# A change to a kernel

A Trainium2 kernel in Tile. Each change is traced through the code before it is run; then its result is given, and at the end why.

## The inputs

From the reference program:

~~~python
kernel_name = 'mk_adj_resnorm_d4_adj_512_bc7d25'
~~~

The reference program's inputs, by name, type and shape:

~~~text
x: float32 [128, 128, 512]
adj: float32 [128, 128, 128]
L0_gnn_kernel: float32 [512, 512]
L0_gnn_bias: float32 [512]
L1_gnn_W_qk: float32 [128, 512]
L1_gnn_W_v: float32 [512, 512]
L2_gnn_W: float32 [512, 1024]
L3_gnn_W: float32 [512, 512]
L3_gnn_b: float32 [512]
~~~

## The kernel

This version passes the check below.

~~~python
from contextlib import ExitStack, contextmanager
import numpy as np
import concourse.bass as bass
import concourse.tile as tile
from concourse import mybir
from concourse.masks import make_identity
from concourse._compat import with_exitstack
FP = mybir.dt.float32
AF = mybir.ActivationFunctionType
ALU = mybir.AluOpType
AX = mybir.AxisListType
P = 128
G = 4
F = 512
C = F // P
H = F // 2
ATT = 64
LN_EPS = 1e-5
DEG_EPS = 1e-6
B11, T1, B21, B22, T2, T3, T4 = range(7)
class Ref:
    def __init__(self, tile_, steps, idx, quads):
        self.tile, self.steps, self.idx, self.quads = tile_, steps, idx, quads
    def __getitem__(self, key):
        k = key if isinstance(key, tuple) else (key,)
        quads = self.quads
        if k[0] != slice(None):
            start, stop, _ = k[0].indices(P)
            quads = range(start // 32, (stop + 31) // 32)
        return Ref(self.tile, self.steps + (lambda v: v[key],), self.idx[k[1:]], quads)
    def rearrange(self, pattern, **sizes):
        left, right = (s.split()[1:] for s in pattern.replace("(", " ( ").replace(")", " ) ").split("->"))
        groups, names, inside = [], [], False
        for s in left:
            if s in "()":
                inside = s == "("
                if inside:
                    groups.append([])
            else:
                if not inside:
                    groups.append([])
                groups[-1].append(s)
        dims = {}
        for g, n in zip(groups, self.idx.shape):
            known = [sizes[s] for s in g if s in sizes]
            for s in g:
                dims[s] = sizes.get(s, n // int(np.prod(known, dtype=int)))
        names = [s for g in groups for s in g]
        order = [s for s in right if s not in "()"]
        idx = self.idx.reshape([dims[s] for s in names]).transpose([names.index(s) for s in order])
        shape, inside = [], False
        for s in right:
            if s == "(":
                inside, size = True, 1
            elif s == ")":
                inside = False
                shape.append(size)
            elif inside:
                size *= dims[s]
            else:
                shape.append(dims[s])
        return Ref(self.tile, self.steps + (lambda v: v.rearrange(pattern, **sizes),), idx.reshape(shape), self.quads)
    def to_broadcast(self, shape):
        return Ref(self.tile, self.steps + (lambda v: v.to_broadcast(shape),),
                   np.broadcast_to(self.idx, shape[1:]), self.quads)
    def real(self):
        v = self.tile.real()
        for s in self.steps:
            v = s(v)
        return v
    def blocks(self):
        return [(q, b) for b in np.unique(self.idx // 32).tolist() for q in self.quads]
class Planned:
    def __init__(self, pool, shape, dtype, kw):
        self.args = pool, shape, dtype, kw
        self.value, self.ops, self.writer, self.readers = None, [], {}, {}
    def real(self):
        if self.value is None:
            pool, shape, dtype, kw = self.args
            self.value = pool.tile(shape, dtype, **kw)
        return self.value
class Op:
    def __init__(self, engine):
        self.engine, self.dur, self.lat, self.calls, self.preds, self.succs = engine, 0, 0, [], set(), []
        self.last, self.start, self.end = float("inf"), None, None
class Plan:
    ENGINES = ("tensor", "vector", "scalar", "gpsimd", "sync")
    HOP = 200
    def __init__(self, nc, est):
        self.nc, self.est, self.ops, self.tags, self.group = nc, est, [], {}, None
        for e in self.ENGINES:
            setattr(self, e, Recorder(self, e))
    def tile(self, pool, shape, tag, name, bufs):
        t = Planned(pool, shape, FP, dict(tag=tag, name=name, bufs=bufs))
        self.tags.setdefault((id(pool), tag, bufs), []).append(t)
        return Ref(t, (), np.arange(int(np.prod(shape[1:]))).reshape(shape[1:]), range(P // 32))
    @contextmanager
    def unit(self):
        self.group = Op("tensor")
        yield
        self.close()
    def close(self):
        op, self.group = self.group, None
        self.ops.append(op)
    def record(self, engine, method, args, kw):
        op = self.group if self.group is not None and engine == "tensor" else Op(engine)
        op.calls.append((method, args, kw))
        dur, op.lat = self.est(engine, method, args, kw)
        op.dur += dur
        out = kw.get("out", args[0] if args else None)
        outs = [v for v in (out, kw.get("accum_out")) if isinstance(v, Ref)]
        ins = [v for k, v in list(enumerate(args)) + list(kw.items())
               if isinstance(v, Ref) and v is not out and k != "accum_out"]
        for v in ins:
            self.touch(op, v, False)
        for v in outs:
            self.touch(op, v, True)
        op.preds.discard(op)
        if op is not self.group:
            self.ops.append(op)
    def touch(self, op, ref, write):
        t = ref.tile
        if not t.ops or t.ops[-1] is not op:
            t.ops.append(op)
        for b in ref.blocks():
            w = t.writer.get(b)
            if w is not None:
                op.preds.add(w)
            if write:
                op.preds.update(t.readers.pop(b, ()))
                t.writer[b] = op
            else:
                t.readers.setdefault(b, set()).add(op)
    def schedule(self):
        number = {op: i for i, op in enumerate(self.ops)}
        for (_, tag, bufs), tiles in self.tags.items():
            used = []
            for t in sorted((t for t in tiles if t.ops), key=lambda t: number[t.ops[0]]):
                if len(used) == bufs:
                    old = used.pop(min(range(bufs), key=lambda i: number[used[i].ops[-1]]))
                    assert number[old.ops[-1]] < number[t.ops[0]], (tag, bufs)
                    t.ops[0].preds.update(old.ops)
                used.append(t)
        now = 0
        for op in self.ops:
            assert all(number[p] < number[op] for p in op.preds)
            for p in op.preds:
                p.succs.append(op)
            if op.engine == "tensor":
                op.last = now
                now += op.dur
        for op in reversed(self.ops):
            due = min([s.last - self.hop(op, s) for s in op.succs], default=now)
            op.last = min(op.last, due - op.dur)
        queue = {e: [] for e in self.ENGINES}
        waiting = {op: len(op.preds) for op in self.ops}
        free = dict.fromkeys(self.ENGINES, 0)
        pe = [op for op in self.ops if op.engine == "tensor"]
        for op in self.ops:
            if not op.preds:
                queue[op.engine].append((0, number[op], op))
        done = []
        while len(done) < len(self.ops):
            best = None
            for e in self.ENGINES:
                q = queue[e]
                if e == "tensor":
                    q = [c for c in q if c[2] is pe[0]]
                if not q:
                    continue
                at = max(free[e], min(c[0] for c in q))
                pick = min((c for c in q if c[0] <= at), key=lambda c: (c[2].last, c[1]))
                for c in q:
                    if at < c[0] < at + pick[2].dur and c[2].last < at + pick[2].dur and c[2].last < pick[2].last:
                        pick, at = c, c[0]
                if best is None or at < best[0]:
                    best = at, e, pick
            at, e, pick = best
            queue[e].remove(pick)
            op = pick[2]
            op.start, op.end = at, at + op.dur
            free[e] = op.end
            if e == "tensor":
                pe.pop(0)
            done.append(op)
            for s in op.succs:
                waiting[s] -= 1
                if not waiting[s]:
                    queue[s.engine].append((max(p.end + self.hop(p, s) for p in s.preds), number[s], s))
        return done
    def hop(self, p, s):
        return p.lat if p.engine == s.engine and p.engine != "sync" else p.lat + self.HOP
    def emit(self):
        for op in self.schedule():
            for method, args, kw in op.calls:
                getattr(getattr(self.nc, op.engine), method)(
                    *[v.real() if isinstance(v, Ref) else v for v in args],
                    **{k: v.real() if isinstance(v, Ref) else v for k, v in kw.items()})
class Recorder:
    def __init__(self, plan, engine):
        self.plan, self.engine = plan, engine
    def __getattr__(self, method):
        return lambda *args, **kw: self.plan.record(self.engine, method, args, kw)
class Pool:
    def __init__(self, plan, pool, bufs):
        self.plan, self.pool, self.bufs = plan, pool, bufs
    def tile(self, shape, dtype, tag, name, bufs=None):
        return self.plan.tile(self.pool, shape, tag, name, bufs or self.bufs)
def estimate(engine, method, args, kw):
    out = args[0]
    n = out.idx.size if isinstance(out, Ref) else 0
    if engine == "tensor":
        return (max(109, 0.85 * n) if method == "transpose" else 2 * max(100, 0.833 * n + 2.5)), 100
    if engine == "sync":
        return 450, 5000
    if method == "dma_start":
        return 450, 8000
    if engine == "scalar":
        return (380 if method == "activation" else 160) + 0.83 * n, 0
    if engine == "gpsimd":
        if ALU.pow in args:
            return 400 + 150 * n, 0
        return 200 + 2.09 * n, 0
    if method in ("bn_stats", "tensor_reduce"):
        n = args[1].idx.size
    return 160 + 1.04 * n, 0
@with_exitstack
def kernel_body(
    ctx: ExitStack,
    tc: tile.TileContext,
    x: bass.AP,
    adj: bass.AP,
    w0: bass.AP,
    b0: bass.AP,
    wqkT: bass.AP,
    wvT: bass.AP,
    w2T: bass.AP,
    w3: bass.AP,
    b3: bass.AP,
    out: bass.AP,
):
    nc = Plan(tc.nc, estimate)
    B = x.shape[0]
    NT = B // G
    const = Pool(nc, ctx.enter_context(tc.tile_pool(name="const", bufs=1)), 1)
    xp = Pool(nc, ctx.enter_context(tc.tile_pool(name="xp", bufs=4)), 4)
    ap = Pool(nc, ctx.enter_context(tc.tile_pool(name="ap", bufs=2)), 2)
    tp = Pool(nc, ctx.enter_context(tc.tile_pool(name="tp", bufs=4)), 4)
    sp = Pool(nc, ctx.enter_context(tc.tile_pool(name="sp", bufs=4)), 4)
    ps_b = Pool(nc, ctx.enter_context(tc.tile_pool(name="ps_b", bufs=5, space=bass.MemoryType.PSUM)), 5)
    ps_t = Pool(nc, ctx.enter_context(tc.tile_pool(name="ps_t", bufs=3, space=bass.MemoryType.PSUM)), 3)
    ctx.enter_context(tc.manual_schedule())
    st = {}
    def load(t):
        a = ap.tile([P, G, P], FP, tag="adj", name=f"adj_{t}", bufs=2)
        nc.sync.dma_start(a, adj[t * G:(t + 1) * G].rearrange("g n m -> n g m"))
        xi = xp.tile([P, G, F], FP, tag="x", name=f"x_{t}")
        nc.sync.dma_start(xi, x[t * G:(t + 1) * G].rearrange("g n f -> n g f"))
        st["adj", t], st["x", t] = a, xi
    load(0)
    def weight(src, name, queue):
        w = const.tile([P, 7, 2, H], FP, tag=name, name=name)
        for h in range(2):
            s = src[h * H:(h + 1) * H, :].rearrange("(c p) (j m) -> j p c m", p=P, j=2)
            for j in range(2):
                queue.dma_start(w[:, 2 * h + j], s[j])
        return w
    def weight_sums(w, eng):
        eng.tensor_tensor(w[:, T3], w[:, B22], w[:, T1], ALU.subtract)
        eng.tensor_tensor(w[:, T1], w[:, T1], w[:, B11], ALU.subtract)
        eng.tensor_tensor(w[:, T2], w[:, B22], w[:, T1], ALU.subtract)
        eng.tensor_tensor(w[:, T4], w[:, B21], w[:, T2], ALU.subtract)
    def broadcast_row(src, name, queue):
        r = const.tile([P, F], FP, tag=name, name=name)
        queue.dma_start(r, bass.AP(tensor=src.tensor, offset=src.offset, ap=[[0, P], [1, F]]))
        return r
    ident = const.tile([P, P], FP, tag="ident", name="ident")
    make_identity(tc.nc, ident.real())
    nhalf = const.tile([P, G], FP, tag="nhalf", name="nhalf")
    nc.vector.memset(nhalf, -0.5)
    w0_sb = weight(w0, "w0_sb", nc.scalar)
    b0_sb = broadcast_row(b0, "b0_sb", nc.scalar)
    wqk_sb = const.tile([P, C, 2 * ATT], FP, tag="wqk_sb", name="wqk_sb")
    nc.sync.dma_start(wqk_sb, wqkT.rearrange("(c p) m -> p c m", p=P))
    wv_sb = weight(wvT, "wv_sb", nc.sync)
    load(1)
    w2x_sb = weight(w2T[0:F, :], "w2x_sb", nc.sync)
    w2a_sb = weight(w2T[F:2 * F, :], "w2a_sb", nc.sync)
    w3_sb = weight(w3, "w3_sb", nc.sync)
    b3_sb = broadcast_row(b3, "b3_sb", nc.sync)
    def per_graph(v):
        return v[:, :, None].to_broadcast([P, G, P])
    def prep_rows(t):
        a = st["adj", t]
        deg = sp.tile([P, G], FP, tag="deg", name=f"deg_{t}")
        nc.vector.tensor_reduce(deg, a, AX.X, ALU.add)
        dh = sp.tile([P, G], FP, tag="dh", name=f"dh_{t}")
        nc.vector.tensor_scalar(dh, deg, 1.0, None, ALU.add)
        d = sp.tile([P, G], FP, tag="d", name=f"d_{t}")
        nc.gpsimd.tensor_tensor(d, dh, nhalf, ALU.pow)
        dm = sp.tile([P, G], FP, tag="dm", name=f"dm_{t}")
        nc.vector.tensor_scalar(dm, deg, DEG_EPS, None, ALU.max)
        rdeg = sp.tile([P, G], FP, tag="rdeg", name=f"rdeg_{t}")
        nc.vector.reciprocal(rdeg, dm)
        ar = ap.tile([P, G, P], FP, tag="ar", name=f"ar_{t}", bufs=1)
        nc.vector.tensor_tensor(ar, a, per_graph(rdeg), ALU.mult)
        an = ap.tile([P, G, P], FP, tag="an", name=f"an_{t}", bufs=1)
        nc.vector.tensor_tensor(an, a, ident[:, None, :].to_broadcast([P, G, P]), ALU.add)
        nc.vector.tensor_tensor(an, an, per_graph(d), ALU.mult)
        st["ar", t], st["an", t], st["d", t], st["dm", t] = ar, an, d, dm
    def prep_transpose(t):
        ar, an, d = st.pop(("ar", t)), st.pop(("an", t)), st["d", t]
        p_n = ps_t.tile([P, G, P], FP, tag="pt", name=f"p_an_{t}")
        with nc.unit():
            for g in range(G):
                nc.tensor.transpose(p_n[:, g, :], an[:, g, :], ident)
        anT = ap.tile([P, G, P], FP, tag="anT", name=f"anT_{t}", bufs=3)
        nc.vector.tensor_tensor(anT, p_n, per_graph(d), ALU.mult)
        p_r = ps_t.tile([P, G, P], FP, tag="pt", name=f"p_ar_{t}")
        with nc.unit():
            for g in range(G):
                nc.tensor.transpose(p_r[:, g, :], ar[:, g, :], ident)
        arT = ap.tile([P, G, P], FP, tag="arT", name=f"arT_{t}", bufs=2)
        nc.scalar.copy(arT, p_r)
        st["arT", t], st["anT", t] = arT, anT
    def left(name, t):
        st[name, t] = tp.tile([P, G, C, P], FP, tag="left", name=f"{name}_{t}")
    def aggregate(name, t, g, aT):
        xin = st["x", t]
        p = ps_t.tile([P, C, P], FP, tag="pt", name=f"p_{name}_{t}_{g}")
        with nc.unit():
            for c in range(C):
                nc.tensor.matmul(p[:, c, :], xin[:, g, c * P:(c + 1) * P], aT[:, g, :], start=True, stop=True)
        nc.scalar.copy(st[name, t][:, g], p)
    def transpose_x(name, t, g):
        xin = st["x", t]
        p = ps_t.tile([P, C, P], FP, tag="pt", name=f"p_{name}_{t}_{g}")
        with nc.unit():
            for c in range(C):
                nc.tensor.transpose(p[:, c, :], xin[:, g, c * P:(c + 1) * P], ident)
        nc.scalar.copy(st[name, t][:, g], p)
    def left_sums(name, t, eng=nc.gpsimd):
        a = st[name, t].rearrange("p (q r) (h c) n -> p q r h c n", r=2, h=2)
        a11, a12, a21, a22 = a[:, :, 0, 0], a[:, :, 0, 1], a[:, :, 1, 0], a[:, :, 1, 1]
        s1, s2, s3, s4 = (tp.tile([P, 2, 2, P], FP, tag=f"s{i}", name=f"{name}s{i}_{t}", bufs=3) for i in (1, 2, 3, 4))
        eng.tensor_tensor(s1, a21, a22, ALU.add)
        eng.tensor_tensor(s2, s1, a11, ALU.subtract)
        eng.tensor_tensor(s3, a11, a21, ALU.subtract)
        eng.tensor_tensor(s4, a12, s2, ALU.subtract)
        st[name, t] = {B11: a11, B21: a12, B22: s4, T4: a22, T1: s1, T2: s2, T3: s3}
    tails = []
    def finish_tails():
        while tails:
            tails.pop(0)()
    def project(name, t, parts, first, c11, fin, hooks=None, after=lambda: None, early=True):
        hooks = hooks or {}
        def region():
            return ps_b.tile([P, 2, H], FP, tag="pb", name=f"p_{name}_{t}")
        def product(p, k, fresh):
            with nc.unit():
                for q in range(2):
                    for i, (left_, w) in enumerate(parts):
                        for c in range(2):
                            nc.tensor.matmul(p[:, q, :], left_[k][:, q, c, :], w[:, k, c, :],
                                             start=(fresh and q == 0 and i == 0 and c == 0),
                                             stop=(i == len(parts) - 1 and c == 1), skip_group_check=True)
            for f in hooks.get(k, ()):
                f()
        def block(tag):
            return tp.tile([P, 2, H], FP, tag=tag, name=f"{tag}_{name}_{t}", bufs=2)
        g, q, v = region(), None, None
        product(g, B11, True)
        sa, sb = first(g, block)
        finish_tails()
        if early:
            product(g, B21, False)
            c11(g, block)
        q = region()
        product(q, T1, True)
        u5 = block("u5")
        nc.vector.tensor_tensor(u5, q, sb, ALU.add)
        if not early:
            product(g, B21, False)
            c11(g, block)
        v = region()
        product(v, T2, True)
        u2 = block("u2")
        nc.vector.tensor_tensor(u2, v, sb, ALU.add)
        product(q, B22, False)
        nc.vector.tensor_tensor(u2, q, u2, ALU.add)
        fin(0, 1, u2)
        norm_stats(name, t, 0)
        product(v, T3, False)
        nc.vector.tensor_tensor(u5, v, u5, ALU.add)
        fin(1, 1, u5)
        def tail():
            product(v, T4, False)
            nc.vector.tensor_tensor(sa, v, sa, ALU.add)
            fin(1, 0, sa)
            norm_stats(name, t, 1)
            after()
        tails.append(tail)
    def half(z, r, h):
        return z.rearrange("p (q r) f -> p q r f", r=2)[:, :, r, h * H:(h + 1) * H]
    def copy_first(p, block):
        s = block("s")
        nc.scalar.copy(s, p)
        return s, s
    def norm_stats(name, t, r):
        z = st["x", t]
        mv = sp.tile([P, 2, 2], FP, tag="mv", name=f"mv{name}_{t}_{r}")
        for q in range(2):
            s = sp.tile([P, 6], FP, tag="bn", name=f"bn{name}_{t}_{r}_{q}")
            nc.vector.bn_stats(s, z[:, 2 * q + r, :])
            nc.vector.bn_aggr(mv[:, q, :], s)
        rstd = sp.tile([P, 2], FP, tag="rstd", name=f"rstd{name}_{t}_{r}")
        mr = sp.tile([P, 2], FP, tag="mr", name=f"mr{name}_{t}_{r}")
        nmr = sp.tile([P, 2], FP, tag="nmr", name=f"nmr{name}_{t}_{r}")
        nc.gpsimd.tensor_scalar(rstd, mv[:, :, 1], LN_EPS, None, ALU.add)
        nc.gpsimd.tensor_tensor(rstd, rstd, nhalf[:, 0:2], ALU.pow)
        nc.gpsimd.tensor_tensor(mr, mv[:, :, 0], rstd, ALU.mult)
        nc.scalar.mul(nmr, mr, -1.0)
        for q in range(2):
            zg = z[:, 2 * q + r, :]
            nc.scalar.activation(zg, zg, AF.Identity, bias=nmr[:, q:q + 1], scale=rstd[:, q:q + 1])
    def l0_agg(t, eng=nc.gpsimd):
        left("agg0", t)
        for g in range(G):
            aggregate("agg0", t, g, st["anT", t])
        left_sums("agg0", t, eng)
    def relu_add(t):
        def fin(r, h, blk):
            z = half(st["x", t], r, h)
            nc.vector.scalar_tensor_tensor(z, blk, 0.0, z, ALU.max, ALU.add)
        return fin
    def bias(h):
        return b0_sb[:, None, h * H:(h + 1) * H].to_broadcast([P, 2, H])
    def l0_out(t, hooks=None):
        fin = relu_add(t)
        def first(p, block):
            sa, sb = copy_first(p, block)[0], block("sb")
            nc.gpsimd.tensor_tensor(sb, sa, bias(1), ALU.add)
            nc.gpsimd.tensor_tensor(sa, sa, bias(0), ALU.add)
            return sa, sb
        def c11(p, block):
            c = block("sb")
            nc.vector.tensor_tensor(c, p, bias(0), ALU.add)
            fin(0, 0, c)
        project("o0", t, [(st.pop(("agg0", t)), w0_sb)], first, c11, fin, hooks)
    def l1_xT(t):
        left("xT1", t)
        for g in (0, 2, 1, 3):
            transpose_x("xT1", t, g)
    def l1_qk(t):
        xT = st.pop(("x1T", t))
        p = ps_t.tile([P, G, 2 * ATT], FP, tag="pt", name=f"p_qk_{t}")
        with nc.unit():
            for g in range(G):
                for c in range(C):
                    nc.tensor.matmul(p[:, g, :], xT[:, g, c, :], wqk_sb[:, c, :], start=(c == 0), stop=(c == C - 1))
        kd = tp.tile([P, G, ATT + 1], FP, tag="kd", name=f"kd_{t}", bufs=1)
        nc.scalar.copy(kd[:, :, 0:ATT], p[:, :, ATT:2 * ATT])
        nc.scalar.copy(kd[:, :, ATT], st["d", t])
        qs = tp.tile([P, G, ATT], FP, tag="qs", name=f"qs_{t}", bufs=1)
        nc.scalar.mul(qs, p[:, :, 0:ATT], 1.0 / ATT ** 0.5)
        st["qk", t] = qs, kd
    def l1_scores(t):
        qs, kd = st.pop(("qk", t))
        d, dm = st["d", t], st["dm", t]
        p = ps_t.tile([P, G, ATT + 1], FP, tag="pt", name=f"p_sc_{t}")
        with nc.unit():
            for g in range(G):
                nc.tensor.matmul(p[:, g, :], st["arT", t][:, g, :], kd[:, g, :], start=True, stop=True)
        w = sp.tile([P, G], FP, tag="w", name=f"w_{t}")
        scr = tp.tile([P, G, ATT], FP, tag="scr", name=f"scr_{t}", bufs=1)
        nc.vector.tensor_tensor(scr, p[:, :, 0:ATT], qs, ALU.mult)
        nc.vector.tensor_reduce(w, scr, AX.X, ALU.add)
        nc.vector.tensor_tensor(w, w, dm, ALU.mult)
        rs = sp.tile([P, G], FP, tag="rs", name=f"rs_{t}")
        nc.vector.tensor_tensor(rs, p[:, :, ATT], dm, ALU.mult)
        nc.vector.tensor_tensor(rs, rs, d, ALU.add)
        nc.vector.tensor_tensor(rs, rs, d, ALU.mult)
        st["w", t], st["rs", t] = w, rs
    def l1_softmax(t):
        p = ps_t.tile([P, P], FP, tag="pt", name=f"p_w_{t}")
        nc.tensor.transpose(p[:G, :], st.pop(("w", t)), ident)
        mx = sp.tile([G, 1], FP, tag="mx", name=f"mx_{t}")
        nc.vector.tensor_reduce(mx, p[:G, :], AX.X, ALU.max)
        nmx = sp.tile([G, 1], FP, tag="nmx", name=f"nmx_{t}")
        nc.vector.tensor_scalar(nmx, mx, -1.0, None, ALU.mult)
        e = sp.tile([G, P], FP, tag="e", name=f"e_{t}", bufs=2)
        ssum = sp.tile([G, 1], FP, tag="ssum", name=f"ssum_{t}")
        nc.scalar.activation(e, p[:G, :], AF.Exp, bias=nmx, scale=1.0, accum_out=ssum)
        rsum = sp.tile([G, 1], FP, tag="rsum", name=f"rsum_{t}")
        nc.vector.reciprocal(rsum, ssum)
        nc.vector.tensor_scalar(e, e, rsum, None, ALU.mult)
        st["e", t] = e
    def l1_weights(t):
        p = ps_t.tile([P, P], FP, tag="pt", name=f"p_ws_{t}")
        nc.tensor.transpose(p[:, :G], st.pop(("e", t)), ident[:G, :G])
        ws = sp.tile([P, G], FP, tag="ws", name=f"ws_{t}")
        nc.vector.tensor_copy(ws, p[:, :G])
        st["ws", t] = ws
    def l1_out(t, hooks=None):
        z = st["x", t]
        def fin(r, h, blk):
            for q in range(2):
                g = 2 * q + r
                zg = z[:, g, h * H:(h + 1) * H]
                nc.vector.scalar_tensor_tensor(zg, blk[:, q, :], st["ws", t][:, g:g + 1], zg, ALU.mult, ALU.add)
        project("v", t, [(st.pop(("xT1", t)), wv_sb)], copy_first, lambda p, b: fin(0, 0, p), fin, hooks,
                early=False)
    def l2_in(t):
        left("xT2", t)
        left("agg2", t)
        for g in (0, 2, 1, 3):
            transpose_x("xT2", t, g)
        left_sums("xT2", t)
        for g in (0, 2, 1, 3):
            aggregate("agg2", t, g, st["arT", t])
        left_sums("agg2", t)
    def l2_out(t, hooks=None):
        fin = relu_add(t)
        project("o2", t, [(st.pop(("xT2", t)), w2x_sb), (st.pop(("agg2", t)), w2a_sb)],
                copy_first, lambda p, b: fin(0, 0, p), fin, hooks)
    def l3_agg(t):
        left("agg3", t)
        for g in (0, 2, 1, 3):
            aggregate("agg3", t, g, st["anT", t])
        left_sums("agg3", t)
    def l3_bias(t):
        z = st["x", t]
        for g in range(G):
            nc.vector.scalar_tensor_tensor(z[:, g, :], b3_sb, st["rs", t][:, g:g + 1], z[:, g, :],
                                           ALU.mult, ALU.add)
    def l3_out(t, hooks=None):
        def fin(r, h, blk):
            z = half(st["x", t], r, h)
            nc.vector.tensor_tensor(z, blk, z, ALU.add)
        project("o3", t, [(st.pop(("agg3", t)), w3_sb)], copy_first, lambda p, b: fin(0, 0, p), fin, hooks,
                after=lambda: store(t))
    def store(t):
        nc.sync.dma_start(out[t * G:(t + 1) * G].rearrange("g n f -> n g f"), st["x", t])
        for k in [k for k in st if k[1] == t]:
            del st[k]
    prep_rows(0)
    prep_transpose(0)
    weight_sums(w0_sb, nc.gpsimd)
    l0_agg(0, nc.vector)
    for t in range(NT + 1):
        a, b = t < NT, t >= 1
        more = t + 1 < NT
        u = t - 1
        if more:
            if b:
                load(t + 1)
            prep_rows(t + 1)
        def scores_in():
            l1_xT(t)
            st["x1T", t] = st["xT1", t]
            left_sums("xT1", t)
        if a:
            l0_out(t)
        if not b:
            weight_sums(wv_sb, nc.vector)
            for w in (w2x_sb, w2a_sb, w3_sb):
                weight_sums(w, nc.gpsimd)
        if a and b:
            l2_out(u, {B21: [lambda: prep_transpose(t + 1)] if more else [], T2: [scores_in], B22: [lambda: l1_qk(t)], T3: [lambda: l1_scores(t)],
                       T4: [lambda: l1_softmax(t)]})
        elif b:
            l2_out(u)
        else:
            finish_tails()
            scores_in()
            l1_qk(t)
            l1_scores(t)
            l1_softmax(t)
            prep_transpose(t + 1)
        if more:
            l0_agg(t + 1)
        finish_tails()
        if a:
            l1_out(t, {T1: [lambda: l1_weights(t)], T3: [lambda: l3_agg(u)] if b else []})
        elif b:
            l3_agg(u)
        if b:
            l3_bias(u)
            l3_out(u)
        else:
            finish_tails()
        if a:
            l2_in(t)
    finish_tails()
    nc.emit()
def kernel(**inputs):
    import numpy as np
    import concourse.bacc as bacc
    from concourse.bass_utils import run_bass_kernel_spmd
    layouts = [
        ("x", lambda v: v),
        ("adj", lambda v: v),
        ("L0_gnn_kernel", lambda v: v),
        ("L0_gnn_bias", lambda v: v),
        ("L1_gnn_W_qk", lambda v: v.T),
        ("L1_gnn_W_v", lambda v: v.T),
        ("L2_gnn_W", lambda v: v.T),
        ("L3_gnn_W", lambda v: v),
        ("L3_gnn_b", lambda v: v),
    ]
    nc = bacc.Bacc("TRN2", target_bir_lowering=False, num_devices=1)
    arrays, args = {}, []
    for name, lay in layouts:
        a = np.ascontiguousarray(lay(np.asarray(inputs[name])))
        arrays[f"in_{name}_dram"] = a
        args.append(nc.dram_tensor(f"in_{name}_dram", a.shape, mybir.dt.from_np(a.dtype), kind="ExternalInput").ap())
    shape = inputs["x"].shape
    args.append(nc.dram_tensor("out_0_dram", shape, FP, kind="ExternalOutput").ap())
    with tile.TileContext(nc) as tc:
        kernel_body(tc, *args)
    r = run_bass_kernel_spmd(nc, [arrays], core_ids=[0])
    return r.results[0]["out_0_dram"]
~~~

## The check

Each version is built for the chip and then run in the instruction-level simulator with its race detector on. The run must end, and the outputs must be finite and agree with the reference within bounds. A version can fail by a data race, a semaphore race, a deadlock, NaN or inf, wrong values, a read of memory that it has not written, or a refusal by the build. The simulator fills memory that was never written with NaN and refuses most reads of bytes that still belong to an earlier tile. Tile gives a tile its slot at its first write; tiles of one tag take their slots in the order in which the code first writes them, while other ready work may be reordered; a deadlock over slots is found when the kernel is built. The race detector takes semaphore waits and drains, with what follows from them, as order. Queue order serves between TensorE's matmuls and transposes, except in the row-tile case below; on another engine it does not order a compute instruction's write after an earlier compute instruction's read, whatever the distance. It also counts as data races, when nothing orders them, two engines on one PSUM bank and 32-partition quadrant, reads included; two matmuls from different row tiles of one tiling mode into one bank and quadrant; and two Pool instructions in which different Q7 cores both read or both write the same 16 partitions, the cores being counted from each operand's start partition. A wait on an engine's compute instruction covers its earlier compute instructions. Most reads of SBUF or PSUM bytes last written under another tensor's name are refused, padding included.

## Change 1, to the kernel above

~~~diff
--- before.py
+++ after.py
@@ -10,6 +10,8 @@
 ALU = mybir.AluOpType
 AX = mybir.AxisListType
 P = 128
+K = 32
+Q = P // K
 G = 4
 F = 512
 C = F // P
@@ -70,6 +72,13 @@
         return v
     def blocks(self):
         return [(q, b) for b in np.unique(self.idx // 32).tolist() for q in self.quads]
+class Whole(Ref):
+    def __init__(self, tile_, steps=()):
+        super().__init__(tile_, steps, np.zeros(1, dtype=int), range(1))
+    def __getitem__(self, key):
+        return Whole(self.tile, self.steps + (lambda v: v[key],))
+    def rearrange(self, pattern, **sizes):
+        return Whole(self.tile, self.steps + (lambda v: v.rearrange(pattern, **sizes),))
 class Planned:
     def __init__(self, pool, shape, dtype, kw):
         self.args = pool, shape, dtype, kw
@@ -87,12 +96,14 @@
     ENGINES = ("tensor", "vector", "scalar", "gpsimd", "sync")
     HOP = 200
     def __init__(self, nc, est):
-        self.nc, self.est, self.ops, self.tags, self.group = nc, est, [], {}, None
+        self.nc, self.est, self.ops, self.tags, self.group, self.dram = nc, est, [], {}, None, None
         for e in self.ENGINES:
             setattr(self, e, Recorder(self, e))
     def tile(self, pool, shape, tag, name, bufs):
         t = Planned(pool, shape, FP, dict(tag=tag, name=name, bufs=bufs))
         self.tags.setdefault((id(pool), tag, bufs), []).append(t)
+        if pool is self.dram:
+            return Whole(t)
         return Ref(t, (), np.arange(int(np.prod(shape[1:]))).reshape(shape[1:]), range(P // 32))
     @contextmanager
     def unit(self):
@@ -211,10 +222,9 @@
     n = out.idx.size if isinstance(out, Ref) else 0
     if engine == "tensor":
         return (max(109, 0.85 * n) if method == "transpose" else 2 * max(100, 0.833 * n + 2.5)), 100
-    if engine == "sync":
-        return 450, 5000
     if method == "dma_start":
-        return 450, 8000
+        size = max(int(np.prod(v.shape)) if isinstance(v, bass.AP) else v.idx.size * 32 * len(v.quads) for v in args)
+        return max(450, 4 * size / 190) if engine == "sync" else 450, 2500
     if engine == "scalar":
         return (380 if method == "activation" else 160) + 0.83 * n, 0
     if engine == "gpsimd":
@@ -243,11 +253,13 @@
     B = x.shape[0]
     NT = B // G
     const = Pool(nc, ctx.enter_context(tc.tile_pool(name="const", bufs=1)), 1)
-    xp = Pool(nc, ctx.enter_context(tc.tile_pool(name="xp", bufs=4)), 4)
+    xp = Pool(nc, ctx.enter_context(tc.tile_pool(name="xp", bufs=3)), 3)
     ap = Pool(nc, ctx.enter_context(tc.tile_pool(name="ap", bufs=2)), 2)
     tp = Pool(nc, ctx.enter_context(tc.tile_pool(name="tp", bufs=4)), 4)
     sp = Pool(nc, ctx.enter_context(tc.tile_pool(name="sp", bufs=4)), 4)
     ps_b = Pool(nc, ctx.enter_context(tc.tile_pool(name="ps_b", bufs=5, space=bass.MemoryType.PSUM)), 5)
+    nc.dram = ctx.enter_context(tc.tile_pool(name="scratch", bufs=2, space=bass.MemoryType.DRAM))
+    scratch = Pool(nc, nc.dram, 2)
     ps_t = Pool(nc, ctx.enter_context(tc.tile_pool(name="ps_t", bufs=3, space=bass.MemoryType.PSUM)), 3)
     ctx.enter_context(tc.manual_schedule())
     st = {}
@@ -258,12 +270,17 @@
         nc.sync.dma_start(xi, x[t * G:(t + 1) * G].rearrange("g n f -> n g f"))
         st["adj", t], st["x", t] = a, xi
     load(0)
-    def weight(src, name, queue):
+    def weight(src, name, queue, turned=False):
         w = const.tile([P, 7, 2, H], FP, tag=name, name=name)
         for h in range(2):
-            s = src[h * H:(h + 1) * H, :].rearrange("(c p) (j m) -> j p c m", p=P, j=2)
             for j in range(2):
-                queue.dma_start(w[:, 2 * h + j], s[j])
+                s = src[:, j * H:(j + 1) * H]
+                if turned:
+                    s = s.rearrange("(b h c k) m -> h b k c m", b=Q, h=2, c=2)[h]
+                    for b in range(Q):
+                        queue.dma_start(w[b * K:(b + 1) * K, 2 * h + j], s[b])
+                else:
+                    queue.dma_start(w[:, 2 * h + j], s.rearrange("(h c p) m -> h p c m", h=2, c=2)[h])
         return w
     def weight_sums(w, eng):
         eng.tensor_tensor(w[:, T3], w[:, B22], w[:, T1], ALU.subtract)
@@ -284,7 +301,7 @@
     nc.sync.dma_start(wqk_sb, wqkT.rearrange("(c p) m -> p c m", p=P))
     wv_sb = weight(wvT, "wv_sb", nc.sync)
     load(1)
-    w2x_sb = weight(w2T[0:F, :], "w2x_sb", nc.sync)
+    w2x_sb = weight(w2T[0:F, :], "w2x_sb", nc.sync, turned=True)
     w2a_sb = weight(w2T[F:2 * F, :], "w2a_sb", nc.sync)
     w3_sb = weight(w3, "w3_sb", nc.sync)
     b3_sb = broadcast_row(b3, "b3_sb", nc.sync)
@@ -302,27 +319,34 @@
         nc.vector.tensor_scalar(dm, deg, DEG_EPS, None, ALU.max)
         rdeg = sp.tile([P, G], FP, tag="rdeg", name=f"rdeg_{t}")
         nc.vector.reciprocal(rdeg, dm)
-        ar = ap.tile([P, G, P], FP, tag="ar", name=f"ar_{t}", bufs=1)
-        nc.vector.tensor_tensor(ar, a, per_graph(rdeg), ALU.mult)
-        an = ap.tile([P, G, P], FP, tag="an", name=f"an_{t}", bufs=1)
-        nc.vector.tensor_tensor(an, a, ident[:, None, :].to_broadcast([P, G, P]), ALU.add)
-        nc.vector.tensor_tensor(an, an, per_graph(d), ALU.mult)
-        st["ar", t], st["an", t], st["d", t], st["dm", t] = ar, an, d, dm
+        ana = ap.tile([P, 2, G, P], FP, tag="ana", name=f"ana_{t}", bufs=1)
+        nc.vector.tensor_tensor(ana[:, 0], a, ident[:, None, :].to_broadcast([P, G, P]), ALU.add)
+        nc.vector.tensor_tensor(ana[:, 0], ana[:, 0], per_graph(d), ALU.mult)
+        nc.vector.tensor_tensor(ana[:, 1], a, per_graph(rdeg), ALU.mult)
+        st["ana", t], st["d", t], st["dm", t] = ana, d, dm
+    def prep_tiles(t):
+        st["anT", t] = ap.tile([P, G, P], FP, tag="anT", name=f"anT_{t}", bufs=3)
+        st["arT", t] = ap.tile([P, G, P], FP, tag="arT", name=f"arT_{t}", bufs=2)
+        return st["anT", t], st["arT", t], st.pop(("ana", t)), st["d", t]
     def prep_transpose(t):
-        ar, an, d = st.pop(("ar", t)), st.pop(("an", t)), st["d", t]
-        p_n = ps_t.tile([P, G, P], FP, tag="pt", name=f"p_an_{t}")
-        with nc.unit():
-            for g in range(G):
-                nc.tensor.transpose(p_n[:, g, :], an[:, g, :], ident)
-        anT = ap.tile([P, G, P], FP, tag="anT", name=f"anT_{t}", bufs=3)
-        nc.vector.tensor_tensor(anT, p_n, per_graph(d), ALU.mult)
-        p_r = ps_t.tile([P, G, P], FP, tag="pt", name=f"p_ar_{t}")
-        with nc.unit():
-            for g in range(G):
-                nc.tensor.transpose(p_r[:, g, :], ar[:, g, :], ident)
-        arT = ap.tile([P, G, P], FP, tag="arT", name=f"arT_{t}", bufs=2)
-        nc.scalar.copy(arT, p_r)
-        st["arT", t], st["anT", t] = arT, anT
+        anT, arT, ana, d = prep_tiles(t)
+        for i, done in ((0, lambda p: nc.vector.tensor_tensor(anT, p, per_graph(d), ALU.mult)),
+                        (1, lambda p: nc.scalar.copy(arT, p))):
+            p = ps_t.tile([P, G, P], FP, tag="pt", name=f"p_a{i}_{t}")
+            with nc.unit():
+                for g in range(G):
+                    nc.tensor.transpose(p[:, g, :], ana[:, i, g, :], ident)
+            done(p)
+    def prep_turn(t):
+        anT, arT, ana, d = prep_tiles(t)
+        s = scratch.tile([Q, P, 2 * G, K], FP, tag="sa", name=f"sa_{t}")
+        nc.sync.dma_start(s.rearrange("b n e j -> n e b j"), ana.rearrange("p k g (b j) -> p (k g) b j", b=Q))
+        y = ap.tile([P, Q, 2 * G, K], FP, tag="ya", name=f"ya_{t}", bufs=1)
+        for b in range(Q):
+            nc.sync.dma_start(y[b * K:(b + 1) * K], s[b].rearrange("(a i) e j -> i a e j", i=K))
+        nc.vector.transpose(anT.rearrange("p g (a i) -> p a g i", a=Q), y[:, :, 0:G, :])
+        nc.vector.tensor_tensor(anT, anT, per_graph(d), ALU.mult)
+        nc.vector.transpose(arT.rearrange("p g (a i) -> p a g i", a=Q), y[:, :, G:2 * G, :])
     def left(name, t):
         st[name, t] = tp.tile([P, G, C, P], FP, tag="left", name=f"{name}_{t}")
     def aggregate(name, t, g, aT):
@@ -339,6 +363,16 @@
             for c in range(C):
                 nc.tensor.transpose(p[:, c, :], xin[:, g, c * P:(c + 1) * P], ident)
         nc.scalar.copy(st[name, t][:, g], p)
+    def turn_x(name, t, r):
+        z = st["x", t].rearrange("p (q r) f -> p q r f", r=2)[:, :, r]
+        s = scratch.tile([Q, P, 2, P], FP, tag="sx", name=f"{name}s_{t}_{r}")
+        nc.sync.dma_start(s.rearrange("b n q f -> n q b f"), z.rearrange("p q (b f) -> p q b f", b=Q))
+        y = tp.tile([P, Q, 2, P], FP, tag="y", name=f"{name}y_{t}_{r}", bufs=2)
+        for b in range(Q):
+            nc.sync.dma_start(y[b * K:(b + 1) * K], s[b].rearrange("(a i) q f -> i a q f", i=K))
+        for q in range(2):
+            nc.vector.transpose(st[name, t][:, 2 * q + r].rearrange("p c (a i) -> p a c i", a=Q),
+                                y[:, :, q].rearrange("p a (c j) -> p a c j", c=C))
     def left_sums(name, t, eng=nc.gpsimd):
         a = st[name, t].rearrange("p (q r) (h c) n -> p q r h c n", r=2, h=2)
         a11, a12, a21, a22 = a[:, :, 0, 0], a[:, :, 0, 1], a[:, :, 1, 0], a[:, :, 1, 1]
@@ -367,7 +401,7 @@
             for f in hooks.get(k, ()):
                 f()
         def block(tag):
-            return tp.tile([P, 2, H], FP, tag=tag, name=f"{tag}_{name}_{t}", bufs=2)
+            return tp.tile([P, 2, H], FP, tag=tag, name=f"{tag}_{name}_{t}", bufs=1 if tag in ("u5", "sb") else 2)
         g, q, v = region(), None, None
         product(g, B11, True)
         sa, sb = first(g, block)
@@ -443,7 +477,7 @@
             nc.gpsimd.tensor_tensor(sa, sa, bias(0), ALU.add)
             return sa, sb
         def c11(p, block):
-            c = block("sb")
+            c = block("u2")
             nc.vector.tensor_tensor(c, p, bias(0), ALU.add)
             fin(0, 0, c)
         project("o0", t, [(st.pop(("agg0", t)), w0_sb)], first, c11, fin, hooks)
@@ -510,12 +544,13 @@
                 nc.vector.scalar_tensor_tensor(zg, blk[:, q, :], st["ws", t][:, g:g + 1], zg, ALU.mult, ALU.add)
         project("v", t, [(st.pop(("xT1", t)), wv_sb)], copy_first, lambda p, b: fin(0, 0, p), fin, hooks,
                 early=False)
-    def l2_in(t):
+    def l2_turn(t):
         left("xT2", t)
+        for r in range(2):
+            turn_x("xT2", t, r)
+        left_sums("xT2", t)
+    def l2_agg(t):
         left("agg2", t)
-        for g in (0, 2, 1, 3):
-            transpose_x("xT2", t, g)
-        left_sums("xT2", t)
         for g in (0, 2, 1, 3):
             aggregate("agg2", t, g, st["arT", t])
         left_sums("agg2", t)
@@ -551,22 +586,24 @@
         a, b = t < NT, t >= 1
         more = t + 1 < NT
         u = t - 1
-        if more:
-            if b:
-                load(t + 1)
-            prep_rows(t + 1)
         def scores_in():
             l1_xT(t)
             st["x1T", t] = st["xT1", t]
             left_sums("xT1", t)
         if a:
             l0_out(t)
+        if more:
+            if b:
+                load(t + 1)
+            prep_rows(t + 1)
+            if b:
+                prep_turn(t + 1)
         if not b:
             weight_sums(wv_sb, nc.vector)
             for w in (w2x_sb, w2a_sb, w3_sb):
                 weight_sums(w, nc.gpsimd)
         if a and b:
-            l2_out(u, {B21: [lambda: prep_transpose(t + 1)] if more else [], T2: [scores_in], B22: [lambda: l1_qk(t)], T3: [lambda: l1_scores(t)],
+            l2_out(u, {T2: [scores_in], B22: [lambda: l1_qk(t)], T3: [lambda: l1_scores(t)],
                        T4: [lambda: l1_softmax(t)]})
         elif b:
             l2_out(u)
@@ -590,7 +627,8 @@
         else:
             finish_tails()
         if a:
-            l2_in(t)
+            l2_turn(t)
+            l2_agg(t)
     finish_tails()
     nc.emit()
 def kernel(**inputs):
~~~

### Trace

1. Hunks in order.
- Constants K=32, Q=4.
- `Whole`, a Ref that stands for a complete DRAM tile; `Plan.dram` selects it.
- `estimate`: new DMA durations; this affects planned order only.
- `xp` bufs 4→3; new DRAM pool `scratch`, bufs 2.
- `weight` rewritten, with `turned=True` for `w2x_sb`.
- `ar`+`an` become `ana` [P,2,G,P], bufs 1; `prep_tiles`; new `prep_turn` (tags `sa`, `ya`).
- `turn_x` (tags `sx`, `y`).
- `block`: `u5` and `sb` get one buffer; `c11` of layer 0 uses `u2`.
- `l2_in` split into `l2_turn` and `l2_agg`; load and prep now follow `l0_out(t)`; the B21 hook is dropped.

2. SBUF space, bytes per partition. Const: five weights 5×14336=71680, biases 4096, `wqk_sb` 2048, ident 512, nhalf padded to about 32, about 78368. Before: xp 32768; ap 4096+4096+6144+4096=18432; tp 32768+24576+16384+1040+1024+1024=76816; sp about 3200. The sum is about 209584.
After: xp −8192, `ya` +4096, `u5` and `sb` −4096, `y` 2×4096=+8192. The net is 0, and `ana` equals `ar`+`an`. The total stays below about 212,800. PSUM stays at 5+3 banks. Closed.

3. Can three x slots hold? The planner asserts `number[old.ops[-1]] < number[t.ops[0]]`. `store(u)` sits in the tail of `l3_out(u)`, recorded in iteration u+1 and run by `finish_tails()` inside the next project, `l0_out(u+2)`. `load(t+1)` now follows `l0_out(t)`, whose tails include `store(t-2)`. For t=1: load(2) takes the third slot. For t=2: `store(0)` is recorded in `l0_out(2)`, then load(3) takes x_0's slot. Middle t: x_{t-1}, x_t, x_{t+1} live. Last: `more` is false and nothing loads. The moved hunk closes this.

4. Can single `u5` and `sb` slots hold? `u5` runs from `nc.vector.tensor_tensor(u5, q, sb, ALU.add)` to `fin(1, 1, u5)`, inside one project body; the tail uses only `sa` and `v`. Hooks hold no project. `sb` as a tile exists only in layer 0's `first`, and its last read is the `u2` add; the other projects pass `s` as sb. `c11`'s former second `sb` now takes `u2`, two slots, finished by `fin(0, 0, c)` before the later `u2`. Two tiles named `u2_o0_t` repeat a name, as two `sb_o0_t` did in the passing version, so the name itself builds. Closed.

5. Slots of adjacency tiles. `arT_{t+1}` is first written in `prep_turn` at iteration t before `l2_out(u)`. It replaces arT_{t-1}, last read by `l2_agg(t-1)` at the end of iteration t-1. `anT_{t+1}` replaces anT_{t-2}, last read by `l3_agg(t-2)` in iteration t-1. `ana_{t+1}` replaces ana_t, whose last reader is the scratch DMA of iteration t-1, or the transposes of `prep_transpose(1)` in iteration 0. `ya` is consumed by two transposes in each trip. Closed.

6. Left tiles (4 slots). At `l2_turn(t)`: agg0_{t+1}, agg3_u (tail pending), xT2_t, then agg2_t make four. xT1_t ended when its tail ran in `l3_out(u)`. The `s1..s4` order, xT2 before agg2, is unchanged. Closed.

7. Values of `prep_turn`. The first DMA sets s[b,n,e,j]=ana[n,e,32b+j]. The reads set y[32b+i,a,e,j]=s[b,32a+i,e,j]=ana[32a+i,e,32b+j]. A VectorE transpose works on 32×32 blocks per the Trainium skill (VectorE transpose paths), so out[32b+j,a,g,i]=ana[32a+i,g,32b+j]. Through `"p g (a i) -> p a g i"` this is anT[m,g,n]=an[n,g,m], then times d[m], as in `prep_transpose`. e=0..3 is `ana[:, 0]` and e=4..7 is `ana[:, 1]`, the row-normalised half that goes to arT. Correct.

8. Values of `turn_x`. y[32b+i,a,q,f]=x[32a+i,q,128b+f]. The transposed block (a,c) gives left[32b+j, g, c, 32a+i]=x[32a+i,g,128b+32c+j]. So partition 32b+j, chunk c holds feature 128b+32c+j. The weight reads `"(b h c k) m -> h b k c m"`: partition 32b+k, half h, chunk c holds row 128b+64h+32c+k. `left_sums` splits chunks as (h c), index 2h+c, and 32(2h+c)=64h+32c. They match. Only xT2 is permuted, and `w2x_sb` is its only partner; `x1T` comes from xT1 through `transpose_x` and agg2 keeps plain `w2a_sb`. Unturned weights: row 256h+128c+p, as before. Correct.

9. Who orders the DRAM round trip? `Whole.blocks()` is always [(0,0)], so each read of s depends on the one write, and a slot's next write depends on all earlier ops through `t.ops[0].preds.update(old.ops)`. The Trainium skill (DMA) says two DMAs on one queue are not ordered and need the completion semaphore. The scratch is a pool tile, so its write and reads are tracked and get semaphores. `y[b*K:(b+1)*K]` marks quad b alone, and four DMAs cover all 128 partitions before the transpose reads them. Closed.

10. Are the operands legal? SBUF-side patterns keep partitions in dim 0: `ana.rearrange("p k g (b j) -> p (k g) b j")` and `z` likewise; each `y` destination starts at 0, 32, 64 or 96. The DRAM side carries the blocking, which the skill recommends. DVE transposes are SBUF to SBUF, fp32, both sizes multiples of 32, three free dims.

11. Suspicion: do the scratch writes carry too many dims? As written they have four: [128,8,4,32] and [128,2,4,128]. On the DRAM side n and e merge (256=8×32), likewise n and q; on the SBUF side `ana` merges to [128,1024] and `z` to [128,2,512]. Each side has three dims or fewer, but a common split of the `turn_x` write needs four. Every earlier DMA needs at most three. The Trainium skill does not say that four are refused. This stays a residual risk of a build refusal, without a printed line that decides it.

12. The planner's parser. For `"p k g (b j) -> p (k g) b j"` groups are [k],[g],[b,j]; `np.prod([], dtype=int)` is 1, so k=2, g=4, j=32. `y[:, :, q]` gives idx (4,128) and c=4 splits it to j=32. `estimate` takes positional args only, and every `dma_start` call passes them so. Closed.

13. Dropped B21 hook: for t≥1 `prep_turn(t+1)` replaces it and for t=0 `prep_transpose(1)` remains. `l0_agg(t+1)` finds `anT` in `st`. `tails` still run: in iteration 0 `finish_tails()` precedes `scores_in()`.

14. Weighing: slots, space, permutation and tracking all close. The riskiest new access is the scratch read `s[b]` after its write, closed by the pool tile's tracked dependence with `Whole.blocks()`. The four-dim scratch write remains the one open point. The forecast is a pass.

Verdict before the run: it passes the check (chance of passing: 69 in 100).

### Result

The version deadlocked.

~~~text
DeadlockException: Deadlock detected!
Tile ana_2_355 (needed by I-356, InstTensorTensor from kernel.py::207) is waiting for a slot of tag 'ana' of pool 'ap' (bufs=1); all of that tag's slots are held by ana_1_164.
If the tiles on a line above must be live at the same time, raise bufs= for their tag or give some of them another tag.
  line 657, in kernel: with tile.TileContext(nc) as tc:
~~~

## Trying a fix

The message says that I-356, a tensor_tensor, needs ana_2 while ana_1 holds the only slot of tag ana. `schedule` orders slot reuse with `t.ops[0].preds.update(old.ops)`, which holds back only the first recorded write, `ana[:, 0]`. The write of `ana[:, 1]` covers other blocks and needs only `a` and `rdeg`, so the planner may emit it before the transposes that read ana_1. Merging `ar` and `an` into `ana` set this off: both writes of the old `an` were chained. A repair must put every operation of the new tile after every operation of the old one. The four quadrant DMAs into `ya` and `y`, and the separate writes of `left` tiles, carry the same slip, so the planner is the place to mend it, rather than the order of writes in `prep_rows`.

~~~diff
--- before.py
+++ after.py
@@ -151,5 +151,6 @@
                     old = used.pop(min(range(bufs), key=lambda i: number[used[i].ops[-1]]))
                     assert number[old.ops[-1]] < number[t.ops[0]], (tag, bufs)
-                    t.ops[0].preds.update(old.ops)
+                    for op in t.ops:
+                        op.preds.update(old.ops)
                 used.append(t)
         now = 0
~~~

Every operation of ana_2, ya, y and left tiles now follows all uses of the tile it replaces, so no half can take a slot early. The existing assert puts the old tile's last operation before the new tile's first, so the added edges all point backwards and make no cycle. Space and tile counts stay unchanged. The planned order shifts, and the four-dimensional scratch DMAs may hide a later refusal or race; a pass remains more likely. Chance of passing: 80 in 100.

The patched version was refused by the build.

~~~text
ValueError: Unable to balance aps with more than 3 dims for APs xT2s_0_0_571 and x_0_95 with shapes [256, 4, 1, 128] and [128, 2, 4, 128]; aps [[128, 256], [32768, 4], [1, 1], [1, 128]] and [[2048, 128], [1024, 2], [128, 4], [1, 128]]
  Generated at kernel.py:208
  line 658, in kernel: with tile.TileContext(nc) as tc:
~~~

### A second try, on top of the first

The slot wait for ana_2 is no longer reported; a refusal that it hid now shows, the open point of trace step 11. The first DMA of `turn_x` writes all four feature blocks at once. On the DRAM side of xT2s_0_0, n and q merge to [128, 256], then b steps 32768 and f steps 1. On the side of x_0, q steps 1024, b steps 128 and f steps 1, under the partitions. A common split is [128, 2, 4, 128], four dims, and the build balances at most three. `prep_turn` also writes all four blocks at once: n and e merge in the scratch and e, b and j in `ana`. One DMA per block b removes that dim from both sides. The scratch layout and the reads, which need [32, 4, 256], can stay.

~~~diff
--- before.py
+++ after.py
@@ -342,5 +342,7 @@
         anT, arT, ana, d = prep_tiles(t)
         s = scratch.tile([Q, P, 2 * G, K], FP, tag="sa", name=f"sa_{t}")
-        nc.sync.dma_start(s.rearrange("b n e j -> n e b j"), ana.rearrange("p k g (b j) -> p (k g) b j", b=Q))
+        rows = ana.rearrange("p k g j -> p (k g) j")
+        for b in range(Q):
+            nc.sync.dma_start(s[b], rows[:, :, b * K:(b + 1) * K])
         y = ap.tile([P, Q, 2 * G, K], FP, tag="ya", name=f"ya_{t}", bufs=1)
         for b in range(Q):
@@ -368,5 +370,6 @@
         z = st["x", t].rearrange("p (q r) f -> p q r f", r=2)[:, :, r]
         s = scratch.tile([Q, P, 2, P], FP, tag="sx", name=f"{name}s_{t}_{r}")
-        nc.sync.dma_start(s.rearrange("b n q f -> n q b f"), z.rearrange("p q (b f) -> p q b f", b=Q))
+        for b in range(Q):
+            nc.sync.dma_start(s[b], z[:, :, b * P:(b + 1) * P])
         y = tp.tile([P, Q, 2, P], FP, tag="y", name=f"{name}y_{t}_{r}", bufs=2)
         for b in range(Q):
~~~

The writes become [128, 8, 32] and [128, 2, 128] on both sides, three dims each, and store the same elements at the same places. `Whole` chains the four writes in the plan and every read follows the last. Each scratch tile now has eight DMAs instead of five; space is unchanged. What remains is that the strided VectorE transposes or the round trip's ordering may hide another fault. A pass is likely. Chance of passing: 83 in 100.

The patched version passed the check.

The pass confirms both patches together on the simulator; the patched version was not run on a chip. They cure the faults. The loop over `t.ops` also adds edges to operations that already follow the guarded writes; those edges add no real order. "A repair must put every operation" is too strong: the writes that depend on no other operation of the tile suffice. Each scratch write gives up its single DMA for four. No run tested the `prep_turn` split, or the guard on `y`, `ya` and `left`, alone.

## Why change 1 failed

Two rules decide the case. Tile gives a tile its slot at its first emitted write, and under `tc.manual_schedule()` each engine keeps the emitted order, so with no spare slot a planner that reorders must not emit any write of the new tile ahead of work on its engine that the old tile's last uses need. The old `ar` had one write, and the two of `an` were chained, so there the guard on `t.ops[0]` was enough.

The build must also split the last run of one side of a DMA to match that of the other, with each side then within three dims; merging on each side alone is not enough, and the transfers of the passing kernel needed no more.

On a chip. The build stops while the instructions are being ordered, so no program exists and nothing reaches a chip.

The trace in hindsight. Step 5 went wrong. It named the last reader of the old `ana` in recorded order, then closed. It assumed that `schedule()` keeps all writes of the new tile behind that reader.

Step 9 quoted the deciding line, `t.ops[0].preds.update(old.ops)`, and was right for the scratch tiles, where `Whole` maps every access to one block. Step 5 closed `ya` without asking whether the line reaches all four quadrant DMAs, and step 12 checked the parser but never asked which blocks the two halves of `ana` touch. Step 6 counted the `left` slots rightly, but it too closed without asking whether the line reaches all four writes of each such tile.

The code would have shown it: `np.unique(self.idx // 32)` gives blocks 0 to 15 for `ana[:, 0]` and 16 to 31 for `ana[:, 1]`, and `touch` adds an edge only on a shared block. The assertion in `schedule()` compares recorded numbers alone, so it could pass while the planned order failed.

Step 11 counted rightly that a common split of the `turn_x` write needs four dims and that every earlier DMA needs at most three. It left this as a residual risk, and the second message shows that it was a refusal.

Step 14 repeated the error of step 5 by saying that the slots close, and forecast a pass with the point of step 11 still open.

To carry over. When a tile is written in parts, as after merging two tiles into one, in a kernel whose planner reorders operations, list every write of the tile that depends on no other operation of it. Check that the slot-reuse dependency reaches each of them, not just the first recorded. For each new DMA, count the dims of each side after the longer last run is split to match the shorter, not after merging alone.
